# A change to a kernel

A Trainium2 kernel in raw Bass. Each change is traced through the code before it is run; then its result is given, and at the end why.

## The inputs

From the reference program:

~~~python
kernel_name = 'mk_adj_resnorm_d1_adj_r2_fb7ef5'
~~~

The reference program's inputs, by name, type and shape:

~~~text
x: float32 [128, 128, 384]
adj: float32 [128, 128, 128]
L0_gnn_Wl: float32 [2, 384, 384]
L0_gnn_bl: float32 [2, 384]
L0_gnn_Ws: float32 [2, 384, 384]
L0_gnn_bs: float32 [2, 384]
L0_gnn_Wr: float32 [2, 384, 384]
L0_gnn_br: float32 [2, 384]
L0_gnn_ln_w: float32 [2, 384]
L0_gnn_ln_b: float32 [2, 384]
~~~

## The kernel

This version passes the check below. Lines that stand in the diff are not repeated here, as marked.

~~~python
from contextlib import ExitStack
import concourse.bass as bass
from concourse import mybir
F32 = mybir.dt.float32
F32R = mybir.dt.float32r
ALU = mybir.AluOpType
# ... lines 7 to 12 stand in the diff
NEGMAX, EXPSUM, ADJSUM, DENOM, DIAG, COLS = range(6)
ATTN_EPS = 1e-10
GNN_EPS = 1e-12
OUT_EPS = 1e-5
MOST = 3.4e38
def graph_block(nc: bass.Bass, xT: bass.AP, x: bass.AP, adj: bass.AP, WT: bass.AP, bias: bass.AP,
                gain_cols: bass.AP, shift_cols: bass.AP, gain_row: bass.AP, shift_row: bass.AP, out: bass.AP):
    G, N, D = x.shape
    C = D // P
    assert N == P and D == C * P and G % 4 == 0 and G >= 12
    SCALE = float(D) ** -0.5
    FIRST, LAST = 4, G - 4
    UNROLL = 4
    END = G + 4
    with ExitStack() as ctx:
        def sb(name, shape, dtype=F32):
            return ctx.enter_context(nc.sbuf_tensor(name, shape, dtype))
        def bank(name, shape):
            return ctx.enter_context(nc.psum_tensor(name, shape, F32))
        def sem(name):
            return ctx.enter_context(nc.semaphore(name))
        w_raw = sb("w_raw", [P, 2, 3, C, D])
        w = sb("w", [P, 2, 3, 2, C, D], F32R)
        bias_all = sb("bias_all", [P, 2, 3, D])
        gain1 = sb("gain1", [P, C])
        shift1 = sb("shift1", [P, C])
        gain2 = sb("gain2", [P, D])
        shift2 = sb("shift2", [P, D])
        ident = sb("ident", [P, P])
        ident_r = sb("ident_r", [P, P], F32R)
        sides = sb("sides", [P, 2, P])
        neg_half = sb("neg_half", [P, 1])
        xt_raw = sb("xt_raw", [P, 2, C, N])
        xn = sb("xn", [P, 2, D])
        adj_tile = [sb("adj_layer1", [P, 2, N]), sb("adj_layer2", [P, 2, N])]
        hT = [sb("hT_layer1", [P, 2, 2, C, N], F32R), sb("hT_layer2", [P, 2, 2, C, N], F32R)]
        cross = [sb(f"cross{k}", [P, N], F32R) for k in (1, 2)]
        U = [sb(f"scores{k}", [P, N]) for k in (1, 2)]
        A = [sb(f"attn{k}", [P, N]) for k in (1, 2)]
# ... lines 52 to 57 stand in the diff
        normed = sb("normed", [P, D])
        stats6 = sb("stats6", [P, 3, 6])
        rows = [sb(f"rows{k}", [P, 2, COLS]) for k in (1, 2)]
        y = sb("y", [P, D])
        moments = sb("moments", [P, 3, 2])
        neg_mean = sb("neg_mean", [P, 3])
        eps_units = [sb(f"eps_units{k}", [P, 2]) for k in (1, 2)]
        veps = sb("veps", [P, 3])
        rstd = sb("rstd", [P, 3])
        nbias = sb("nbias", [P, 3])
        o = sb("o", [P, 2, D])
        p_proj = bank("p_proj", [P, 3, 512])
# ... lines 70 to 78 stand in the diff
        s_xt = [sem("s_xt_even"), sem("s_xt_odd")]
# ... lines 80 to 87 stand in the diff
            return [sem(f"{name}1"), sem(f"{name}2")]
        s_hi = per_layer("s_hi")
        s_lo = per_layer("s_lo")
        s_parts = per_layer("s_parts")
        s_score = per_layer("s_score")
        s_cross = per_layer("s_cross")
        s_negmax = per_layer("s_negmax")
        s_exp = per_layer("s_exp")
        s_attn = per_layer("s_attn")
# ... lines 97 to 102 stand in the diff
        s_side_lo = per_layer("s_side_lo")
        s_proj = per_layer("s_proj")
        s_self = per_layer("s_self")
        s_biased = per_layer("s_biased")
        s_self_biased = per_layer("s_self_biased")
        s_proj_hi = per_layer("s_proj_hi")
        s_proj_lo = per_layer("s_proj_lo")
        s_gather = per_layer("s_gather")
        s_whole = per_layer("s_whole")
        s_stats = per_layer("s_stats")
        s_moments = per_layer("s_moments")
        s_veps = per_layer("s_veps")
# ... lines 115 to 120 stand in the diff
        s_shifted = sem("s_shifted")
        s_y = sem("s_y")
        s_y_stats = sem("s_y_stats")
        s_y_moments = sem("s_y_moments")
        s_y_rstd = sem("s_y_rstd")
        s_y_nbias = sem("s_y_nbias")
        s_y_veps = sem("s_y_veps")
        s_o = sem("s_o")
        def live(i, b):
            return not isinstance(i, int) or 0 <= b < G
        def done(eng, s, b):
            if not isinstance(b, int) or b >= 0:
                eng.wait_ge(s, b + 1)
# ... lines 134 to 139 stand in the diff
            eng.wait_ge(s, count)
        def low_projections(op, eng, k, b):
            done(eng, s_proj_hi[k], b)
            op.tensor_tensor(proj_split[k][:, LO], proj[k][:, UP:LOW + 1, :],
                             proj_split[k][:, HI].bitcast(F32), ALU.subtract).then_inc(s_proj_lo[k], 1)
        def last_graph(i):
            return isinstance(i, int) and i == G + 1
        def by_vector(i, k, b):
            return isinstance(i, int) and (0 <= b < 2 if k == 0 else G - 2 <= b < G)
        def run(eng, iteration):
            for i in range(FIRST):
                iteration(i, i % 2)
            with eng.Fori(FIRST, LAST - UNROLL + 1, UNROLL) as i:
                for n in range(UNROLL):
                    iteration(i + n, n % 2)
            for i in range(LAST, END):
                iteration(i, i % 2)
        def col(tile, slot, k):
            return tile[:, slot, k:k + 1]
        block = ctx.enter_context(nc.Block())
        @block.sync
        def _(sp):
            for b in (0, 1, 2):
                if b == 2:
                    done(sp, s_lo[0], 0)
                sp.dma_start(xt_raw[:, b % 2], xT[b]).then_inc(s_xt[b % 2], 16)
                if b == 0:
                    for which in range(3):
                        sp.dma_start(w_raw[:, 0, which], WT[0, :, which]).then_inc(s_w[0][which], 16)
                if b < 2:
                    sp.dma_start(adj_tile[0][:, b], adj[b]).then_inc(s_adj[0][b], 16)
                if b == 1:
                    sp.dma_start(bias_all[:, 0], bias[0].partition_broadcast(P)).then_inc(s_bias[0], 16)
                    for which in range(3):
                        sp.dma_start(w_raw[:, 1, which], WT[1, :, which]).then_inc(s_w[1][which], 16)
                    sp.dma_start(bias_all[:, 1], bias[1].partition_broadcast(P)).then_inc(s_bias[1], 16)
                    sp.dma_start(gain1[:], gain_cols).then_inc(s_const, 16)
# ... lines 177 to 198 stand in the diff
            run(sp, iteration)
            moved(sp, s_out, G - 2, 0)
            moved(sp, s_out, G - 1, 1)
        @block.tensor
        def _(pe):
            def score_step(k, slot, n):
                return nc.tensor.matmul(p_score[k][:, HI:LO + 1, :], hT[k][:, slot, HI, n, :],
                                        hT[k][:, slot, HI:LO + 1, n, :], start=(n == 0), stop=(n == C - 1))
            def project_step(k, slot, which, n):
# ... lines 208 to 239 stand in the diff
                        last = project_step(k, slot, SELF, n)
                    last.then_inc(s_self[k], 1)
# ... lines 242 to 249 stand in the diff
                                                proj_split[k][:, mv, side, :],
                                                start=(side == UP and n == 0), stop=(side == LOW and n == 2))
# ... lines 252 to 275 stand in the diff
        def _(dve):
            def row_moments(k, b, slot):
                done(dve, s_gather[k], b)
                done(dve, s_diag[k], b)
                nc.vector.scalar_tensor_tensor(
                    out=ctx_rows[k], in0=proj[k][:, SELF, :], scalar=col(rows[k], slot, DIAG),
                    in1=p_gather[k][:, 0:D], op0=ALU.mult, op1=ALU.add).then_inc(s_whole[k], 1)
                done(dve, s_whole[k], b)
                nc.vector.bn_stats(stats6[:, k], ctx_rows[k]).then_inc(s_stats[k], 1)
                done_apart(dve, s_stats[k], b)
                nc.vector.bn_aggr(moments[:, k], stats6[:, k]).then_inc(s_moments[k], 1)
            def row_variance(k, b, slot):
                done(dve, s_moments[k], b)
                done(dve, s_denom2[k], b)
                return nc.vector.tensor_scalar(veps[:, k:k + 1], eps_units[k][:, slot:slot + 1], GNN_EPS,
                                               moments[:, k, 1:2], ALU.mult, ALU.add)
            def normalise_layer1(i, q):
                row_moments(0, i - 1, q)
# ... lines 294 to 318 stand in the diff
                done_apart(dve, s_y_stats, b)
                nc.vector.bn_aggr(moments[:, 2], stats6[:, 2]).then_inc(s_y_moments, 1)
                done(dve, s_y_moments, b)
# ... lines 322 to 327 stand in the diff
                if sides_too:
                    done(dve, s_proj[k], b)
                    nc.vector.tensor_tensor(proj[k][:, UP:LOW + 1, :], p_proj[:, UP:LOW + 1, 0:D],
                                            bias_all[:, k, UP:LOW + 1, :], ALU.add).then_inc(s_biased[k], 1)
                else:
                    done(dve, s_self[k], b)
                    nc.vector.tensor_tensor(proj[k][:, SELF, :], p_proj[:, SELF, 0:D],
                                            bias_all[:, k, SELF, :], ALU.add).then_inc(s_self_biased[k], 1)
            def scaled_scores(k, b, slot):
# ... lines 337 to 359 stand in the diff
                dve.wait_ge(s_w_hi[0][UP], c + 1)
                nc.vector.tensor_tensor(w[:, 0, UP, LO, c], w_raw[:, 0, UP, c],
                                        w[:, 0, UP, HI, c].bitcast(F32), ALU.subtract).then_inc(s_w_lo[0], 1)
            low_weights(0, LOW)
            done(dve, s_score[0], 0)
            scaled_scores(0, 0, 0)
            low_weights(0, SELF)
            mask(0, 0, 0)
            def iteration(i, p):
# ... lines 369 to 414 stand in the diff
        @block.scalar
        def _(act):
            def cross_scores(k, b):
                done(act, s_parts[k], b)
                nc.scalar.activation(cross[k][:], p_score[k][:, LO, :], ACT.Copy).then_inc(s_cross[k], 1)
            def exponentials(k, b, slot):
                done(act, s_negmax[k], b)
                nc.scalar.activation(E[k], U[k][:], ACT.Exp, bias=col(rows[k], slot, NEGMAX),
# ... lines 423 to 428 stand in the diff
                nc.scalar.activation(proj_split[k][:, HI], proj[k][:, UP:LOW + 1, :],
                                     ACT.Copy).then_inc(s_proj_hi[k], 1)
# ... lines 431 to 436 stand in the diff
                normalise(2, y[:], o[:, p, :], s_o)
            def high_input(b, slot):
                moved(act, s_xt, b, slot)
                done(act, s_self[0], b - 2)
                nc.scalar.activation(hT[0][:, slot, HI], xt_raw[:, slot], ACT.Copy).then_inc(s_hi[0], 1)
            def high_weights(k, which):
                act.wait_ge(s_w[k][which], 16)
                nc.scalar.activation(w[:, k, which, HI], w_raw[:, k, which],
                                     ACT.Copy).then_inc(s_w_hi[k][which], 1)
            high_input(0, 0)
            cross_scores(0, 0)
            high_weights(0, LOW)
            high_weights(0, SELF)
            exponentials(0, 0, 0)
            def iteration(i, p):
# ... lines 452 to 489 stand in the diff
                if isinstance(i, int) and i == 1:
                    high_weights(1, SELF)
# ... lines 492 to 497 stand in the diff
                                        ALU.subtract).then_inc(s_side_lo[k], 1)
            def reciprocal_root(which):
                return nc.gpsimd.tensor_tensor(rstd[:, which:which + 1], veps[:, which:which + 1], neg_half[:],
                                               ALU.pow)
            def negative_bias(which):
                return nc.gpsimd.tensor_tensor(nbias[:, which:which + 1], neg_mean[:, which:which + 1],
                                               rstd[:, which:which + 1], ALU.mult)
            def deviation_layer1(b):
                done(pool, s_veps[0], b)
                reciprocal_root(0).then_inc(s_rstd[0], 1)
                done(pool, s_rstd[0], b)
                negative_bias(0).then_inc(s_nbias, 1)
            def deviation_layer2(b):
                done(pool, s_veps[1], b)
                reciprocal_root(1).then_inc(s_rstd[1], 1)
            def deviation_output(b):
                done(pool, s_y_veps, b)
                reciprocal_root(2).then_inc(s_y_rstd, 1)
                done(pool, s_y_rstd, b)
                negative_bias(2).then_inc(s_y_nbias, 1)
            def denominator(k, b, slot):
                r = rows[k]
                nc.gpsimd.tensor_scalar(col(r, slot, DENOM), col(r, slot, EXPSUM), ATTN_EPS,
                                        col(r, slot, ADJSUM), ALU.mult, ALU.add).then_inc(s_denom[k], 1)
                done(pool, s_denom[k], b)
                nc.gpsimd.tensor_tensor(eps_units[k][:, slot:slot + 1], col(r, slot, DENOM),
                                        col(r, slot, DENOM), ALU.mult).then_inc(s_denom2[k], 1)
            def low_input(b, slot):
                done(pool, s_hi[0], b)
                nc.gpsimd.tensor_tensor(hT[0][:, slot, LO], xt_raw[:, slot], hT[0][:, slot, HI].bitcast(F32),
                                        ALU.subtract).then_inc(s_lo[0], 1)
            nc.gpsimd.memset(ident[:], 0.0).then_inc(s_setup, 1)
            nc.gpsimd.memset(sides[:], 1.0).then_inc(s_setup, 1)
            nc.gpsimd.memset(neg_half[:], -0.5)
            pool.wait_ge(s_setup, 2)
            nc.gpsimd.affine_select(out=ident[:], in_=ident[:], compare_op=ALU.not_equal, fill=1.0, base=0,
                                    pattern=[[-1, P]], channel_multiplier=1).then_inc(s_setup, 1)
            nc.gpsimd.affine_select(out=sides[:, UP, :], in_=sides[:, UP, :], compare_op=ALU.is_gt, fill=0.0,
                                    base=0, pattern=[[-1, P]], channel_multiplier=1).then_inc(s_setup, 1)
            nc.gpsimd.affine_select(out=sides[:, LOW, :], in_=sides[:, LOW, :], compare_op=ALU.is_gt,
                                    fill=0.0, base=0, pattern=[[1, P]],
                                    channel_multiplier=-1).then_inc(s_setup, 1)
            pool.wait_ge(s_setup, 5)
            low_input(0, 0)
            done(pool, s_attn[0], 0)
# ... lines 543 to 572 stand in the diff
def kernel(x, adj, L0_gnn_Wl, L0_gnn_bl, L0_gnn_Ws, L0_gnn_bs, L0_gnn_Wr, L0_gnn_br, L0_gnn_ln_w, L0_gnn_ln_b):
    import numpy as np
    import concourse.bacc as bacc
    from concourse.bass_utils import run_bass_kernel_spmd
    G, N, D = x.shape
    C = D // P
    W = np.stack([L0_gnn_Wl, L0_gnn_Wr, L0_gnn_Ws], axis=1)
    W = W.reshape(2, 3, D, C, P).transpose(0, 4, 1, 3, 2)
    arrays = {
        "xT": np.asarray(x).reshape(G, N, C, P).transpose(0, 3, 2, 1),
        "x": x,
        "adj": adj,
        "WT": W,
        "bias": np.stack([L0_gnn_bl, L0_gnn_br, L0_gnn_bs], axis=1),
        "gain_cols": np.asarray(L0_gnn_ln_w)[0].reshape(C, P).T,
        "shift_cols": np.asarray(L0_gnn_ln_b)[0].reshape(C, P).T,
        "gain_row": np.asarray(L0_gnn_ln_w)[1],
        "shift_row": np.asarray(L0_gnn_ln_b)[1],
    }
    arrays = {name: np.ascontiguousarray(a) for name, a in arrays.items()}
    nc = bacc.Bacc("TRN2", target_bir_lowering=False, num_devices=1)
    args = [nc.dram_tensor(name, a.shape, mybir.dt.from_np(a.dtype), kind="ExternalInput").ap()
            for name, a in arrays.items()]
    args.append(nc.dram_tensor("out", (G, N, D), F32, kind="ExternalOutput").ap())
    graph_block(nc, *args)
    r = run_bass_kernel_spmd(nc, [arrays], core_ids=[0])
    return r.results[0]["out"]
~~~

## The check

Each version is built for the chip and then run in the instruction-level simulator with its race detector on. The run must end, and the outputs must be finite and agree with the reference within bounds. A version can fail by a data race, a semaphore race, a deadlock, NaN or inf, wrong values, a read of memory that it has not written, or a refusal by the build. The simulator fills memory that was never written with NaN and refuses most reads of bytes that still belong to an earlier tile.

## Change 1, to the kernel above

~~~diff
--- before.py
+++ after.py
@@ -7,6 +7,7 @@
 ACT = mybir.ActivationFunctionType
 AX = mybir.AxisListType
 P = 128
+B = 32
 UP, LOW, SELF = range(3)
 HI, LO = range(2)
 TERMS = [(HI, HI), (LO, HI), (HI, LO)]
@@ -52,6 +53,10 @@
         diag_scratch = [sb(f"diag_scratch{k}", [P, N]) for k in (1, 2)]
         AT = [sb(f"attnT{k}", [P, 2, N]) for k in (1, 2)]
         AT_split = [sb(f"attnT_split{k}", [P, 2, 2, N], F32R) for k in (1, 2)]
+        A_blocks = [sb(f"attn_blocks{k}", [P, N]) for k in (1, 2)]
+        AT_whole = [sb(f"attnT_whole{k}", [P, N]) for k in (1, 2)]
+        rows_blocks = sb("rows_blocks", [P, D])
+        rowsT = sb("rowsT", [P, C, N])
         proj = [sb(f"proj{k}", [P, 3, D]) for k in (1, 2)]
         proj_split = [sb(f"proj_split{k}", [P, 2, 2, D], F32R) for k in (1, 2)]
         gathered = sb("gathered", [P, D])
@@ -70,9 +75,14 @@
         p_gather = [bank("p_gather1", [P, 512]), bank("p_gather2", [P, 512])]
         p_score = [bank("p_score1", [P, 4, N]), bank("p_score2", [P, 4, N])]
         E = [p_score[0][:, 2, :], p_score[1][:, 2, :]]
-        p_attnT = bank("p_attnT", [P, 512])[:, 0:N]
+        p_rows = bank("p_rows", [P, 4, N])
+        p_attnT = p_rows[:, 3, :]
+        ident_p = [p_score[0][:, 3, :], p_score[1][:, 3, :]]
+        attn_mem = [[nc.dram_tensor(f"attn_mem{k}_{slot}", (P, N), F32, kind="Internal").ap()
+                     for slot in range(2)] for k in (1, 2)]
+        rows_mem = [nc.dram_tensor(f"rows_mem_{slot}", (P, D), F32, kind="Internal").ap() for slot in range(2)]
         ctx_rows = [gathered[:], p_gather[1][:, 0:D]]
-        relu_T = p_gather[0][:, 0:D].rearrange("p (c n) -> p c n", c=C)
+        relu_T = p_rows[:, 0:C, :]
         s_w = [[sem(f"s_w{k}_{name}") for name in ("up", "low", "self")] for k in (1, 2)]
         s_bias = [sem("s_bias1"), sem("s_bias2")]
         s_const = sem("s_const")
@@ -80,8 +90,13 @@
         s_xn = [sem("s_xn_even"), sem("s_xn_odd")]
         s_adj = [[sem("s_adj1_even"), sem("s_adj1_odd")], [sem("s_adj2_even"), sem("s_adj2_odd")]]
         s_out = [sem("s_out_even"), sem("s_out_odd")]
+        s_attn_out = [[sem(f"s_attn_out{k}_{name}") for name in ("even", "odd")] for k in (1, 2)]
+        s_attn_in = [[sem(f"s_attn_in{k}_{name}") for name in ("even", "odd")] for k in (1, 2)]
+        s_rows_out = [sem("s_rows_out_even"), sem("s_rows_out_odd")]
+        s_rows_in = [sem("s_rows_in_even"), sem("s_rows_in_odd")]
         s_setup = sem("s_setup")
         s_ident_r = sem("s_ident_r")
+        s_ident_p = sem("s_ident_p")
         s_w_hi = [[sem(f"s_w_hi{k}_{name}") for name in ("up", "low", "self")] for k in (1, 2)]
         s_w_lo = [sem("s_w_lo1"), sem("s_w_lo2")]
         def per_layer(name):
@@ -97,6 +112,7 @@
         s_diag = per_layer("s_diag")
         s_denom = per_layer("s_denom")
         s_denom2 = per_layer("s_denom2")
+        s_attn_blocks = per_layer("s_attn_blocks")
         s_attnT = per_layer("s_attnT")
         s_side = per_layer("s_side")
         s_side_hi = per_layer("s_side_hi")
@@ -115,6 +131,7 @@
         s_rstd = per_layer("s_rstd")
         s_nbias = sem("s_nbias")
         s_normed = sem("s_normed")
+        s_rows_blocks = sem("s_rows_blocks")
         s_normedT = sem("s_normedT")
         s_relu = sem("s_relu")
         s_scaled = sem("s_scaled")
@@ -134,6 +151,17 @@
         def moved(eng, pair, b, slot):
             if not isinstance(b, int) or b >= 0:
                 eng.wait_ge(pair[slot], (b - slot) * 8 + 16)
+        def moved_and_done(eng, pair, b, slot, s):
+            count, moves = b, (b - slot) * 8 + 16
+            if not isinstance(b, int):
+                count, moves = eng.snap(count), eng.snap(moves)
+            if not isinstance(b, int) or b >= 1:
+                eng.wait_ge(s, count)
+            eng.wait_ge(pair[slot], moves)
+        def gathered_in(eng, pair, b, slot):
+            eng.wait_ge(pair[slot], (b - slot) * 32 + 64)
+        def direct(i, b):
+            return isinstance(i, int) and b == G - 1
         def done_apart(eng, s, b):
             count = b + 1 if isinstance(b, int) else eng.snap(b + 1)
             eng.wait_ge(s_setup, 5)
@@ -177,22 +205,52 @@
                     sp.dma_start(shift1[:], shift_cols).then_inc(s_const, 16)
                     sp.dma_start(gain2[:], gain_row.partition_broadcast(P)).then_inc(s_const, 16)
                     sp.dma_start(shift2[:], shift_row.partition_broadcast(P)).then_inc(s_const, 16)
-            done(sp, s_diag[0], 0)
+            def store_attn(k, b, slot):
+                done(sp, s_attn_blocks[k], b)
+                sp.dma_start(attn_mem[k][slot], A_blocks[k][:]).then_inc(s_attn_out[k][slot], 16)
+            def load_attn(k, b, slot):
+                moved_and_done(sp, s_attn_out[k], b, slot, s_side[k])
+                blocks = attn_mem[k][slot].rearrange("(r a) (s b) -> s a r b", a=B, b=B)
+                for s in range(4):
+                    sp.dma_start(AT_whole[k][s * B:(s + 1) * B, :].rearrange("a (r b) -> a r b", b=B),
+                                 blocks[s]).then_inc(s_attn_in[k][slot], 16)
+            def store_rows(b, slot):
+                done(sp, s_rows_blocks, b)
+                sp.dma_start(rows_mem[slot], rows_blocks[:]).then_inc(s_rows_out[slot], 16)
+            def load_rows(b, slot):
+                moved_and_done(sp, s_rows_out, b, slot, s_relu)
+                blocks = rows_mem[slot].rearrange("(r a) (c s b) -> s a c r b", a=B, b=B, c=C)
+                for s in range(4):
+                    sp.dma_start(rowsT[s * B:(s + 1) * B, :, :].rearrange("a c (r b) -> a c r b", b=B),
+                                 blocks[s]).then_inc(s_rows_in[slot], 16)
+            store_attn(0, 0, 0)
             sp.dma_start(adj_tile[0][:, 0], adj[2]).then_inc(s_adj[0][0], 16)
             def iteration(i, p):
                 q = 1 - p
+                if live(i, i) and not direct(i, i):
+                    load_attn(0, i, p)
                 if live(i, i + 3):
                     done(sp, s_lo[0], i + 1)
                     sp.dma_start(xt_raw[:, q], xT[i + 3]).then_inc(s_xt[q], 16)
+                if live(i, i - 1) and not direct(i, i - 1):
+                    store_rows(i - 1, q)
+                if live(i, i - 2) and not direct(i, i - 2):
+                    store_attn(1, i - 2, p)
+                if live(i, i - 1) and not direct(i, i - 1):
+                    load_rows(i - 1, q)
                 if live(i, i):
                     done(sp, s_attn[1], i - 2)
                     sp.dma_start(adj_tile[1][:, p], adj[i]).then_inc(s_adj[1][p], 16)
                 if live(i, i - 2):
                     done(sp, s_y, i - 4)
                     sp.dma_start(xn[:, p], x[i - 2]).then_inc(s_xn[p], 16)
+                if live(i, i - 2) and not direct(i, i - 2):
+                    load_attn(1, i - 2, p)
                 if live(i, i + 3):
                     done(sp, s_attn[0], i + 1)
                     sp.dma_start(adj_tile[0][:, q], adj[i + 3]).then_inc(s_adj[0][q], 16)
+                if live(i, i + 1) and not direct(i, i + 1):
+                    store_attn(0, i + 1, q)
                 if live(i, i - 4):
                     done(sp, s_o, i - 4)
                     sp.dma_start(out[i - 4], o[:, p]).then_inc(s_out[p], 16)
@@ -208,32 +266,36 @@
                 c, (mv, st) = n // 3, TERMS[n % 3]
                 return nc.tensor.matmul(p_proj[:, which, 0:D], hT[k][:, slot, st, c, :],
                                         w[:, k, which, mv, c, :], start=(n == 0), stop=(n == 8))
-            def project_and_score(i, k, b, slot, other, b_other, slot_other, b_before, b_gather=None):
+            def project_and_score(i, k, b, slot, other, b_other, slot_other, b_before, first, last_part,
+                                  b_gather=None):
                 project, score = live(i, b), live(i, b_other)
                 if project:
                     before, b_last = (1 - k, b_before) if live(i, b_before) else (k, b - 1)
                     done(pe, s_biased[before], b_last)
-                if score:
-                    done(pe, s_lo[other], b_other)
                 for n in range(18):
                     if project:
                         if isinstance(b, int) and b == 0 and n % 3 == 0:
                             pe.wait_ge(s_w_lo[k], n // 3 + 1)
                         last = project_step(k, slot, UP + n // 9, n % 9)
-                    if score and n % 2 == 0 and n // 2 < C:
-                        step = score_step(other, slot_other, n // 2)
-                        if n // 2 == C - 1:
+                    if score and n == first:
+                        done(pe, s_lo[other], b_other)
+                        done(pe, s_diag[other], b_other - 1)
+                    if score and n >= first and (n - first) % 2 == 0 and (n - first) // 2 < C:
+                        step = score_step(other, slot_other, (n - first) // 2)
+                        if (n - first) // 2 == C - 1:
                             step.then_inc(s_parts[other], 1)
                     if b_gather is not None and n == 16:
                         gather(k, b_gather)
-                    if score and n == 14:
+                    if score and n == last_part:
                         done(pe, s_cross[other], b_other)
                         nc.tensor.matmul(p_score[other][:, HI, :], cross[other][:], ident_r[:], start=False,
                                          stop=True, skip_group_check=True).then_inc(s_score[other], 1)
                 if project:
                     last.then_inc(s_proj[k], 1)
-                    done(pe, s_attn[k], b)
-                    nc.tensor.transpose(p_attnT, A[k][:], ident[:]).then_inc(s_attnT[k], 1)
+                    if direct(i, b):
+                        done(pe, s_attn[k], b)
+                        nc.tensor.transpose(p_attnT, A[k][:], ident[:]).then_inc(s_attnT[k], 1)
+                    done(pe, s_self_biased[before], b_last)
                     if isinstance(b, int) and b == 0:
                         pe.wait_ge(s_w_lo[k], 3 * C)
                     for n in range(9):
@@ -242,8 +304,7 @@
             def gather(k, b):
                 done(pe, s_side_lo[k], b)
                 done(pe, s_proj_lo[k], b)
-                if k == 1:
-                    done(pe, s_y, b - 1)
+                done(pe, s_whole[0] if k == 0 else s_y, b - 1)
                 for side in (UP, LOW):
                     for n, (mv, st) in enumerate(TERMS):
                         last = nc.tensor.matmul(p_gather[k][:, 0:D], AT_split[k][:, st, side, :],
@@ -252,24 +313,22 @@
                 last.then_inc(s_gather[k], 1)
             pe.wait_ge(s_setup, 5)
             pe.wait_ge(s_ident_r, 1)
-            project_and_score(-1, 1, -3, 1, 0, 0, 0, -1)
+            project_and_score(-1, 1, -3, 1, 0, 0, 0, -1, 0, 14)
             def iteration(i, p):
                 q = 1 - p
                 if last_graph(i):
-                    project_and_score(i, 1, i - 2, p, 1, i - 2, p, i, i - 3)
+                    project_and_score(i, 1, i - 2, p, 1, i - 2, p, i, 0, 14, i - 3)
                     return
-                project_and_score(i, 0, i, p, 1, i - 2, p, i - 3)
+                project_and_score(i, 0, i, p, 1, i - 2, p, i - 3, 4, 16)
                 if live(i, i - 3):
                     gather(1, i - 3)
-                if live(i, i - 1):
+                if live(i, i - 1) and direct(i, i - 1):
                     done(pe, s_normed, i - 1)
                     for c in range(C):
-                        last = nc.tensor.transpose(p_gather[0][:, c * P:(c + 1) * P],
-                                                   normed[:, c * P:(c + 1) * P], ident[:])
+                        last = nc.tensor.transpose(relu_T[:, c, :], normed[:, c * P:(c + 1) * P], ident[:])
                     last.then_inc(s_normedT, 1)
-                project_and_score(i, 1, i - 2, p, 0, i + 1, q, i)
+                project_and_score(i, 1, i - 2, p, 0, i + 1, q, i, 0, 8)
                 if live(i, i):
-                    done(pe, s_lo[1], i - 1)
                     gather(0, i)
             run(pe, iteration)
         @block.vector
@@ -294,25 +353,23 @@
                 row_variance(0, i - 1, q)
                 nc.vector.tensor_scalar(neg_mean[:, 0:1], moments[:, 0, 0:1], -1.0, None,
                                         ALU.mult).then_inc(s_veps[0], 1)
-            def centre_layer2(i, q):
-                row_moments(1, i - 3, q)
-                row_variance(1, i - 3, q).then_inc(s_veps[1], 1)
+            def centre_layer2(i):
                 if isinstance(i, int) and i == 3:
                     dve.wait_ge(s_const, 64)
                 nc.vector.scalar_tensor_tensor(out=ctx_rows[1], in0=ctx_rows[1], scalar=moments[:, 1, 0:1],
                                                in1=gain2[:], op0=ALU.subtract,
                                                op1=ALU.mult).then_inc(s_scaled, 1)
-            def output_rows(i, q):
-                b = i - 3
+            def output_rows(i, p):
+                b = i - 4
                 done(dve, s_rstd[1], b)
                 done(dve, s_scaled, b)
                 nc.vector.scalar_tensor_tensor(out=ctx_rows[1], in0=ctx_rows[1], scalar=rstd[:, 1:2],
                                                in1=shift2[:], op0=ALU.mult, op1=ALU.add).then_inc(s_shifted, 1)
                 done(dve, s_shifted, b)
-                moved(dve, s_xn, b, q)
+                moved(dve, s_xn, b, p)
                 done(dve, s_o, b - 1)
                 nc.vector.scalar_tensor_tensor(out=y[:], in0=ctx_rows[1], scalar=0.0,
-                                               in1=xn[:, q, :], op0=ALU.max,
+                                               in1=xn[:, p, :], op0=ALU.max,
                                                op1=ALU.add).then_inc(s_y, 1)
                 done(dve, s_y, b)
                 nc.vector.bn_stats(stats6[:, 2], y[:]).then_inc(s_y_stats, 1)
@@ -322,6 +379,10 @@
                 nc.vector.tensor_scalar(veps[:, 2:3], moments[:, 2, 1:2], OUT_EPS, None, ALU.add)
                 nc.vector.tensor_scalar(neg_mean[:, 2:3], moments[:, 2, 0:1], -1.0, None,
                                         ALU.mult).then_inc(s_y_veps, 1)
+            def low_rows(b, slot):
+                done(dve, s_hi[1], b)
+                nc.vector.tensor_tensor(hT[1][:, slot, LO], relu_T, hT[1][:, slot, HI].bitcast(F32),
+                                        ALU.subtract).then_inc(s_lo[1], 1)
             def add_bias(k, b, sides_too):
                 if isinstance(b, int) and b == 0:
                     dve.wait_ge(s_bias[k], 16)
@@ -337,23 +398,32 @@
                 nc.vector.tensor_tensor_reduce(U[k][:], p_score[k][:, HI, :], cross[k][:].bitcast(F32), -SCALE,
                                                MOST, ALU.add, ALU.min,
                                                col(rows[k], slot, NEGMAX)).then_inc(s_negmax[k], 1)
-            def mask(k, b, slot):
+            def mask(k, b, slot, apart=False):
                 done(dve, s_exp[k], b)
                 moved(dve, s_adj[k], b, slot)
                 nc.vector.tensor_tensor_reduce(A[k][:], E[k], adj_tile[k][:, slot, :], 1.0, 0.0, ALU.mult,
                                                ALU.add, col(rows[k], slot, ADJSUM)).then_inc(s_attn[k], 1)
-            def cut_sides(k, b, slot):
+                done(dve, s_attn[k], b)
+                if not apart:
+                    nc.vector.transpose(A_blocks[k][:], A[k][:]).then_inc(s_attn_blocks[k], 1)
+                nc.vector.tensor_tensor_reduce(diag_scratch[k][:], A[k][:], ident_p[k], 1.0, 0.0, ALU.mult,
+                                               ALU.add, col(rows[k], slot, DIAG)).then_inc(s_diag[k], 1)
+            def block_rows(b):
+                done(dve, s_normed, b)
+                nc.vector.transpose(rows_blocks[:], normed[:]).then_inc(s_rows_blocks, 1)
+            def cut_sides(k, b):
                 done(dve, s_attnT[k], b)
                 nc.vector.tensor_tensor(AT[k][:], p_attnT.unsqueeze(1).broadcast_to([P, 2, N]), sides[:],
                                         ALU.mult).then_inc(s_side[k], 1)
-                nc.vector.tensor_tensor_reduce(diag_scratch[k][:], p_attnT, ident[:], 1.0, 0.0, ALU.mult,
-                                               ALU.add, col(rows[k], slot, DIAG)).then_inc(s_diag[k], 1)
             def low_weights(k, which):
                 dve.wait_ge(s_w_hi[k][which], 1)
                 nc.vector.tensor_tensor(w[:, k, which, LO], w_raw[:, k, which],
                                         w[:, k, which, HI].bitcast(F32), ALU.subtract).then_inc(s_w_lo[k], C)
             dve.wait_ge(s_setup, 5)
             nc.vector.tensor_copy(ident_r[:], ident[:]).then_inc(s_ident_r, 1)
+            for k in range(2):
+                nc.vector.tensor_copy(ident_p[k], ident[:]).then_inc(s_ident_p, 1)
+            dve.wait_ge(s_ident_p, 2)
             dve.wait_ge(s_w[0][UP], 16)
             for c in range(C):
                 nc.vector.tensor_copy(w[:, 0, UP, HI, c], w_raw[:, 0, UP, c]).then_inc(s_w_hi[0][UP], 1)
@@ -369,46 +439,50 @@
                 q = 1 - p
                 if live(i, i - 1):
                     normalise_layer1(i, q)
+                if live(i, i - 4):
+                    output_rows(i, p)
+                if last_graph(i):
+                    add_bias(1, i - 2, True)
+                if live(i, i - 2):
+                    done(dve, s_score[1], i - 2)
+                if live(i, i - 1) and not direct(i, i - 1):
+                    block_rows(i - 1)
+                if live(i, i - 2):
+                    scaled_scores(1, i - 2, p)
                 if live(i, i):
                     add_bias(0, i, True)
                 if live(i, i - 2):
-                    done(dve, s_score[1], i - 2)
-                if live(i, i):
-                    cut_sides(0, i, p)
-                if live(i, i - 2):
-                    scaled_scores(1, i - 2, p)
+                    mask(1, i - 2, p, direct(i, i - 2))
                 if live(i, i):
                     add_bias(0, i, False)
                 if by_vector(i, 0, i):
                     low_projections(nc.vector, dve, 0, i)
-                if live(i, i - 2):
-                    mask(1, i - 2, p)
                 if isinstance(i, int) and i == 1:
                     low_weights(1, LOW)
-                if live(i, i - 3) and not last_graph(i):
-                    centre_layer2(i, q)
-                if live(i, i - 1):
-                    done(dve, s_hi[1], i - 1)
-                    nc.vector.tensor_tensor(hT[1][:, q, LO], relu_T, hT[1][:, q, HI].bitcast(F32),
-                                            ALU.subtract).then_inc(s_lo[1], 1)
-                if live(i, i - 2):
+                if live(i, i - 1) and direct(i, i - 1):
+                    low_rows(i - 1, q)
+                if last_graph(i):
+                    cut_sides(1, i - 2)
+                if live(i, i - 3):
+                    row_moments(1, i - 3, q)
+                if live(i, i + 1):
+                    done(dve, s_score[0], i + 1)
+                if live(i, i - 3):
+                    row_variance(1, i - 3, q).then_inc(s_veps[1], 1)
+                if live(i, i + 1):
+                    scaled_scores(0, i + 1, q)
+                if live(i, i - 3):
+                    centre_layer2(i)
+                if live(i, i + 1):
+                    mask(0, i + 1, q)
+                if live(i, i - 2) and not last_graph(i):
                     add_bias(1, i - 2, True)
-                if live(i, i + 1):
-                    done(dve, s_score[0], i + 1)
-                if live(i, i - 2):
-                    cut_sides(1, i - 2, p)
-                if last_graph(i):
-                    centre_layer2(i, q)
-                if live(i, i + 1):
-                    scaled_scores(0, i + 1, q)
+                if live(i, i - 1) and not direct(i, i - 1):
+                    low_rows(i - 1, q)
                 if live(i, i - 2):
                     add_bias(1, i - 2, False)
                 if by_vector(i, 1, i - 2):
                     low_projections(nc.vector, dve, 1, i - 2)
-                if live(i, i + 1):
-                    mask(0, i + 1, q)
-                if live(i, i - 3):
-                    output_rows(i, q)
                 if isinstance(i, int) and i < 2:
                     low_weights(1, UP if i == 0 else SELF)
             run(dve, iteration)
@@ -423,6 +497,7 @@
                                      scale=-1.0, accum_out=col(rows[k], slot, EXPSUM)).then_inc(s_exp[k], 1)
             def high_sides(k, b):
                 done(act, s_side[k], b)
+                done(act, s_gather[k], b - 1)
                 nc.scalar.activation(AT_split[k][:, HI], AT[k][:], ACT.Copy).then_inc(s_side_hi[k], 1)
             def high_projections(k, b):
                 done(act, s_biased[k], b)
@@ -431,6 +506,23 @@
             def normalise(which, rows_in, rows_out, s_rows):
                 nc.scalar.activation(rows_out, rows_in, ACT.Identity, bias=nbias[:, which:which + 1],
                                      scale=rstd[:, which:which + 1]).then_inc(s_rows, 1)
+            def relu_rows(i, b, slot):
+                if isinstance(i, int) and i == 1:
+                    act.wait_ge(s_const, 64)
+                done(act, s_lo[1], b - 1)
+                if direct(i, b):
+                    done(act, s_normedT, 0)
+                    rows_in = relu_T
+                else:
+                    gathered_in(act, s_rows_in, b, slot)
+                    rows_in = rowsT[:]
+                for c in range(C):
+                    last = nc.scalar.activation(relu_T[:, c, :], rows_in[:, c, :], ACT.Relu,
+                                                bias=shift1[:, c:c + 1], scale=gain1[:, c:c + 1])
+                last.then_inc(s_relu, 1)
+                done(act, s_relu, b)
+                done(act, s_self[1], b - 2)
+                nc.scalar.activation(hT[1][:, slot, HI], relu_T, ACT.Copy).then_inc(s_hi[1], 1)
             def finish(i, p):
                 moved(act, s_out, i - 6, p)
                 done(act, s_y_nbias, i - 4)
@@ -452,38 +544,35 @@
                 q = 1 - p
                 if live(i, i + 1):
                     high_input(i + 1, q)
-                if live(i, i - 2):
+                if live(i, i - 3) and not direct(i, i - 3):
+                    high_sides(1, i - 3)
+                if live(i, i - 2) and not last_graph(i):
                     cross_scores(1, i - 2)
                 if live(i, i - 1):
                     done(act, s_nbias, i - 1)
+                    if not direct(i, i - 1):
+                        done(act, s_rows_blocks, i - 2)
                     normalise(0, gathered[:], normed[:], s_normed)
+                if live(i, i - 1) and direct(i, i - 1):
+                    relu_rows(i, i - 1, q)
+                if live(i, i - 2) and last_graph(i):
+                    cross_scores(1, i - 2)
+                if live(i, i - 2):
+                    exponentials(1, i - 2, p)
                 if live(i, i):
                     high_sides(0, i)
-                if live(i, i - 2):
-                    exponentials(1, i - 2, p)
-                if live(i, i):
                     high_projections(0, i)
                 if live(i, i - 4):
                     finish(i, p)
                 if live(i, i + 1):
                     cross_scores(0, i + 1)
-                if live(i, i - 1):
-                    if isinstance(i, int) and i == 1:
-                        act.wait_ge(s_const, 64)
-                    done(act, s_normedT, i - 1)
-                    for c in range(C):
-                        last = nc.scalar.activation(relu_T[:, c, :], relu_T[:, c, :], ACT.Relu,
-                                                    bias=shift1[:, c:c + 1], scale=gain1[:, c:c + 1])
-                    last.then_inc(s_relu, 1)
-                    done(act, s_relu, i - 1)
-                    done(act, s_self[1], i - 3)
-                    nc.scalar.activation(hT[1][:, q, HI], relu_T, ACT.Copy).then_inc(s_hi[1], 1)
-                if live(i, i - 2):
+                    exponentials(0, i + 1, q)
+                if live(i, i - 1) and not direct(i, i - 1):
+                    relu_rows(i, i - 1, q)
+                if live(i, i - 2):
+                    high_projections(1, i - 2)
+                if live(i, i - 2) and direct(i, i - 2):
                     high_sides(1, i - 2)
-                if live(i, i + 1):
-                    exponentials(0, i + 1, q)
-                if live(i, i - 2):
-                    high_projections(1, i - 2)
                 if isinstance(i, int) and i == 0:
                     high_weights(1, UP)
                     high_weights(1, LOW)
@@ -492,6 +581,10 @@
             run(act, iteration)
         @block.gpsimd
         def _(pool):
+            def cut_sides(k, b, slot):
+                gathered_in(pool, s_attn_in[k], b, slot)
+                nc.gpsimd.tensor_tensor(AT[k][:], AT_whole[k][:].unsqueeze(1).broadcast_to([P, 2, N]), sides[:],
+                                        ALU.mult).then_inc(s_side[k], 1)
             def low_sides(k, b):
                 done(pool, s_side_hi[k], b)
                 nc.gpsimd.tensor_tensor(AT_split[k][:, LO], AT[k][:], AT_split[k][:, HI].bitcast(F32),
@@ -543,30 +636,36 @@
             denominator(0, 0, 0)
             def iteration(i, p):
                 q = 1 - p
+                if live(i, i - 3):
+                    if not direct(i, i - 3):
+                        low_sides(1, i - 3)
+                if live(i, i - 1):
+                    deviation_layer1(i - 1)
                 if live(i, i - 3) and not by_vector(i, 1, i - 3):
                     low_projections(nc.gpsimd, pool, 1, i - 3)
-                if live(i, i - 4):
-                    deviation_output(i - 4)
-                if live(i, i - 1):
-                    deviation_layer1(i - 1)
+                if live(i, i):
+                    cut_sides(0, i, p)
                 if live(i, i + 1):
                     low_input(i + 1, q)
                 if live(i, i - 2):
                     done(pool, s_attn[1], i - 2)
                 if live(i, i):
                     low_sides(0, i)
+                if live(i, i - 4):
+                    deviation_output(i - 4)
                 if live(i, i - 2):
                     denominator(1, i - 2, p)
                 if live(i, i) and not by_vector(i, 0, i):
                     low_projections(nc.gpsimd, pool, 0, i)
-                if last_graph(i):
-                    low_sides(1, i - 2)
                 if live(i, i - 3):
                     deviation_layer2(i - 3)
                 if live(i, i + 1):
                     done(pool, s_attn[0], i + 1)
-                if live(i, i - 2) and not last_graph(i):
-                    low_sides(1, i - 2)
+                if live(i, i - 2):
+                    if direct(i, i - 2):
+                        low_sides(1, i - 2)
+                    else:
+                        cut_sides(1, i - 2, p)
                 if live(i, i + 1):
                     denominator(0, i + 1, q)
             run(pool, iteration)
~~~

### Trace

1. Hunks in order.
- `B = 32`.
- New SBUF `A_blocks`, `AT_whole`, `rows_blocks`, `rowsT`.
- PSUM `p_rows` [P,4,N] holds `p_attnT` (column 3) and `relu_T`; `ident_p` sits in `p_score[k]` column 3; DRAM `attn_mem`, `rows_mem`.
- New semaphores `s_attn_out/in`, `s_rows_out/in`, `s_ident_p`, `s_attn_blocks`, `s_rows_blocks`.
- Helpers `moved_and_done`, `gathered_in`, `direct`.
- SP: block transposes through DRAM; `done(sp, s_diag[0], 0)` replaced by `store_attn(0,0,0)`.
- PE: scores at `first`/`last_part`; transposes only when `direct`; new `s_diag`, `s_self_biased`, `s_whole` waits.
- DVE: `centre_layer2` split, `output_rows` one trip later, `low_rows`, `block_rows`, transpose and diagonal in `mask`, new order.
- ACT: `s_gather` wait, `relu_rows`, new order.
- Pool: own `cut_sides`, new order.

2. Space and operands. PSUM: 3+2+2+1 = 8 banks. `stop=(n == 8)` with `c = n // 3` gives C=3, D=384. `ident_p` is written by DVE before `dve.wait_ge(s_ident_p, 2)`. The Trainium skill, "PSUM — Partial Sum Buffer", states that `first_mm` clears bits, not data, so column 3 survives the score matmuls. The prologue score matmul shares that bank; PE waits `s_setup`, `s_ident_r`, then `s_lo[0]`. Its ordering against the two `ident_p` copies is not shown by a printed wait: a possible bank conflict. The diagonal reduce has one PSUM input; Pool's `cut_sides` reads SBUF only.

3. DMA counts. `gathered_in` waits `(b-slot)*32+64`: b=0 gives 64, b=2 gives 128, four DMAs of 16 per load. `moved_and_done` for b=2, slot 0: 32, two stores. Consistent. Layout: `s a r b` places block (r,s) of the block-transposed tile at (s,r): a full transpose.

4. Last graph, layer 1. Take G−1 as b. In trip G−1, `load_attn(0, i, p)` is skipped because `direct(i,i)` holds. In trip G−2, `store_attn(0, i+1, q)` is skipped for the same reason. PE trip G−1 does the direct transpose and raises `s_attnT[0]` to 1, its only increment. Who cuts the sides of that graph?
- Pool, trip G−1: `if live(i, i): cut_sides(0, i, p)` carries no `direct` test. It runs `gathered_in(pool, s_attn_in[0], G-1, 1)`.
- G%4==0, so G−1 is odd, slot 1; the wait is (G−2)·32+64. For G=12: 384.
- Slot 1 loads of layer 1: b=1,3,5,7,9 for G=12, five loads of 64 = 320. The load for b=11 is never issued.
The semaphore stops at 320 and Pool waits for 384 for ever. No other printed line increments `s_attn_in[0][1]`; `load_attn` is its only writer. This holds for any G: the count is always 64 short.

5. Check of `direct`. `direct(i, b)` is `isinstance(i, int) and b == G - 1`. Trip G−1 lies in `range(LAST, END)` = G−4..G+3, so i is an int and the test is true. No layer argument enters. The skip in step 4 stands. DVE's `cut_sides` is called only as `cut_sides(1, i-2)` under `last_graph`, and it waits `done(dve, s_attnT[1], G-1)`, a count of G, while `s_attnT[1]` is raised once. A second wait that can never be met, later than the first.

6. What comes earlier decides the outcome, so the first trips are run for hangs. SP prologue: `store_attn(0,0,0)` waits `s_attn_blocks[0]≥1`, raised in prologue `mask(0,0,0)`; then it overwrites `adj_tile[0][:,0]`, read by the first reduce of that mask, ordered through `done(dve, s_attn)` before the transpose. Closed.
Trip 0: SP loads attn (0,0); Pool cuts, ACT `high_sides(0,0)`, Pool `low_sides`. ACT `high_input(1)` precedes, Pool `low_input(1)` follows the cut. PE projects 0, scores (0,1) after `s_lo[0]≥2`, `s_diag[0]≥1`; `done` with negative b is skipped. Progress holds.
Trip 1: DVE `normalise_layer1` → Pool `deviation_layer1(0)` → ACT `normalise` → DVE `block_rows(0)` → SP `store_rows`, `load_rows` → ACT `relu_rows` → DVE `low_rows(0)`. PE trip 2 needs `s_lo[1]≥1` from there. ACT `exponentials(0,2)` needs DVE `scaled_scores(0,2)`, which precedes `low_rows` in DVE order. No cycle.

7. Races in early trips.
- `A_blocks[k]` rewrite: `mask(0,i+1)` transposes over the tile that `store_attn(0,i)` read. DVE earlier did `row_moments(0,i-1)`, not i. But `mask(0,i+1)` waits `s_exp[0]`, and ACT ran `high_sides(0,i)` (waits `s_side[0]≥i+1`, behind the load and the store) before `exponentials(0,i+1)`. Ordered. For layer 2, `high_sides(1,i-3)` precedes `exponentials(1,i-2)` likewise.
- `AT[k]` rewrite by Pool `cut_sides`: earlier `low_sides` on Pool waited `s_side_hi`; the Pool read-then-write of `AT` has no own wait, though the semaphore `s_side_lo` chain through gather partly covers it. Possible, not certain.
- `AT_split` LO rewrite: behind `s_side_hi`, itself behind `s_gather[k]` of b−1. Closed.
- `AT_whole` rewrite: `moved_and_done` waits `s_side[k]≥b`. Closed.
- `rowsT` rewrite: waits `s_relu≥b`. `normed` rewrite: `done(act, s_rows_blocks, i-2)`. `rows_blocks` rewrite in trip i: previous store finished before ACT `relu_rows(i-2)` in trip i−1, ahead of `normalise`, which `block_rows` awaits. Closed.
- `relu_T` rewrite: `done(act, s_lo[1], b-1)`. Closed.
- `xn[:,p]`: SP trip i loads x[i−2] after `s_y≥i-3`, which is `output_rows` b=i−4, same slot. Closed.
- `p_gather[1]`: gather(1,b) waits `s_y≥b`; PE trip i gathers i−3, needs `output_rows(i-4)` of DVE trip i, early in that trip. No cycle.
- `p_score[k]` bank: PE scoring waits `s_diag` of b−1. ACT `cross_scores` reads before `s_score`. Closed.
- `centre_layer2` rewrites `ctx_rows[1]` after `row_variance` waited `s_moments`. Closed.
- `rstd[:,1]` rewritten by `deviation_layer2(i-3)` after `s_veps[1]`, which follows `output_rows(i-4)` with its `s_shifted` wait. Closed.
- `hT[1]` slot, `p_proj`: `s_self[1]`, `s_biased`, `s_self_biased` waits cover them.

8. The prologue bank question of step 2. The score matmul needs xT to land, ACT `high_input` and Pool `low_input`; the DVE copies follow `s_setup≥5` at once. No semaphore links the copies to PE's write of columns 0–1 of `p_score[0]`. The bytes differ, but the Trainium skill, "PSUM — Partial Sum Buffer", warns that different columns of one bank still collide when accesses overlap in time. In time the copies finish well before; whether the detector flags the unordered pair is not shown.

9. Semaphore races. Four DMAs share `s_attn_in` slot, but the wait is for the full 64, and the next load on that slot is issued after `s_side`. Store semaphores: one DMA in flight per slot. No ambiguous count found.

10. Weighing. The hang of step 4 is certain on every schedule: Pool waits in trip G−1 for a load that SP never issues, with the `s_attnT[1]` wait behind it. Possible earlier stops are the unordered bank sharing in the prologue, the Pool read-then-write of `AT`, or a build refusal of the four-dimensional row DMA; none is certain from the printed lines. The forecast is a deadlock near the end of the run.

Verdict before the run: it deadlocks (chance of passing: 2 in 100).

### Result

The version failed with a data race.

~~~text
PsumBankConflict: PSUM bank conflict (core 0): PE WRITE(p_score1) and the earlier DVE WRITE(p_score1) both use PSUM bank 5, partitions 0-31, and nothing orders them: the earlier instruction is DVE instruction #2 and engine PE is only synchronized with DVE instructions through #1.
Prior Instruction I-1672 : DVE TensorCopy out=[dt.float32@p_score1_set+384:[[512, 128], [1, 128]]] in=[dt.float32@ident_set:[[128, 128], [1, 128]]]  update:S[s_ident_p]++1
Current Instruction I-550 :  PE Matmult wait:S[s_lo1]>=1 out=[dt.float32@p_score1_set:[[512, 128], [1, 256]]] in=[dt.float32r@hT_layer1_set:[[1536, 128], [384, 2], [1, 128]], dt.float32r@hT_layer1_set:[[1536, 128], [1, 128]]] start_tensor_calc=True stop_tensor_calc=False tile_size=(128, 128) tile_position=(0, 0) 
~~~

## Trying a fix

Steps 2 and 8 name this gap: `s_ident_r` covers DVE #1; #2 writes `p_score1_set+384`, column 3, unordered before PE's score write. PE is to await both `s_ident_p` copies. The hangs of steps 4 and 5 need mending too: layer 1's attention is to take the memory path throughout, and `s_attnT[1]` rises once.

~~~diff
--- before.py
+++ after.py
@@ -162,5 +162,5 @@
             eng.wait_ge(pair[slot], (b - slot) * 32 + 64)
         def direct(i, b):
-            return isinstance(i, int) and b == G - 1
+            return isinstance(i, int) and i > b and b == G - 1
         def done_apart(eng, s, b):
             count = b + 1 if isinstance(b, int) else eng.snap(b + 1)
@@ -314,4 +314,5 @@
             pe.wait_ge(s_setup, 5)
             pe.wait_ge(s_ident_r, 1)
+            pe.wait_ge(s_ident_p, 2)
             project_and_score(-1, 1, -3, 1, 0, 0, 0, -1, 0, 14)
             def iteration(i, p):
@@ -413,5 +414,5 @@
                 nc.vector.transpose(rows_blocks[:], normed[:]).then_inc(s_rows_blocks, 1)
             def cut_sides(k, b):
-                done(dve, s_attnT[k], b)
+                done(dve, s_attnT[k], 0)
                 nc.vector.tensor_tensor(AT[k][:], p_attnT.unsqueeze(1).broadcast_to([P, 2, N]), sides[:],
                                         ALU.mult).then_inc(s_side[k], 1)
~~~

The count 2 orders both identity copies before any PE score write. With `i > b`, graph G−1 of layer 1 is stored, loaded and cut by Pool, while its rows and layer 2 stay direct; `s_attnT[1]` reaches the awaited 1. For G=12 slot 1 of `s_attn_in[0]` then reaches 384. What remains is a hidden race in the tail, such as Pool's rewrite of `AT`, or a DMA shape problem; passing looks more likely than not. Chance of passing: 77 in 100.

The patched version passed the check.

The patched version ran to its end, and the bank conflict is gone. It was not run on a chip. The patch cures the fault. It gives up the prologue overlap of PE's score matmul with the `ident_p` copies, and the PE transpose for layer 1's last graph, whose store and load now run. The `i > b` test and the count for `s_attnT` were not run alone; the code supports both.

## Why change 1 failed

The check fails two engines on one bank and quadrant with nothing ordering them. The Trainium skill, "PSUM — Partial Sum Buffer", gives the rule: guard by bank and quadrant, not by address. `s_lo[0]` comes from Pool behind ACT and the xT load, with no DVE instruction in that chain. Before the change DVE touched this bank only after `s_score`.

On a chip the pair collides only if the two overlap in time, and that page says a colliding VectorE write is mostly dropped. The copy likely finishes first, but no line guarantees it; not run.

The trace in hindsight. Step 8 found the pair ("No semaphore links the copies to PE's write") and then discounted it: "In time the copies finish well before; whether the detector flags the unordered pair is not shown." It took timing for order, although the missing link is there on every schedule. Step 7 rested the `p_score[k]` bank on the `s_diag` wait, which is skipped for the first graph, so that bank was open in the prologue. Step 10 therefore ranked a certain first fault below a hang in trip G−1.

The hang counts of steps 4 and 5 hold (384 against 320 for G=12). The failing run stopped before that point. The patched version mends both waits and ran to its end.

Step 7 left Pool's rewrite of `AT` as "Possible, not certain". It is closed: `deviation_layer1` and `deviation_layer2` precede the `cut_sides` of their layer and wait on `s_veps`, which stands behind `s_gather` and `s_side_lo`.

To carry over. When a change parks a constant in spare columns of a PSUM bank that another engine uses, look for a semaphore chain, in either direction, between that write and each access that the other engine makes to the same bank and quadrants, prologue included. A missing chain there ranks ahead of any fault in later trips, whatever the likely timing.
